# A change to a kernel

A Trainium2 kernel in Tile for eight cores. Each change is traced through the code before it is run; then its result is given, and at the end why.

## The inputs

From the reference program:

~~~python
kernel_name = 'mk_adaln_d1_jaxref_r4_500914'
~~~

The reference program's inputs, by name, type and shape, before any split over the cores:

~~~text
L0_attn_x: bfloat16 [4, 1024, 256]
L0_attn_norm_w: bfloat16 [256]
L0_attn_norm_b: bfloat16 [256]
L0_attn_in_proj_w: bfloat16 [256, 1024]
L0_attn_conv_w: bfloat16 [512, 4]
L0_attn_conv_b: bfloat16 [512]
L0_attn_x_proj_w: bfloat16 [512, 160]
L0_attn_dt_proj_w: bfloat16 [128, 512]
L0_attn_dt_proj_b: bfloat16 [512]
L0_attn_A_log: bfloat16 [512, 16]
L0_attn_D_param: bfloat16 [512]
L0_attn_out_proj_w: bfloat16 [512, 256]
L0_ffn_Wp1: bfloat16 [256, 128]
L0_ffn_bp1: bfloat16 [128]
L0_ffn_Wp2: bfloat16 [128, 8]
L0_ffn_bp2: bfloat16 [8]
L0_ffn_W1: bfloat16 [8, 256, 512]
L0_ffn_b1: bfloat16 [8, 512]
L0_ffn_W2: bfloat16 [8, 512, 256]
L0_ffn_b2: bfloat16 [8, 256]
L0_ffn_Wo: bfloat16 [256, 256]
L0_ffn_bo: bfloat16 [256]
L0_c: bfloat16 [4, 256]
L0_wmod: bfloat16 [256, 1536]
~~~

## The kernel

This version passes the check below. Parts that the changes do not touch are left out, as marked.

~~~python
import concourse.bass as bass
import concourse.tile as tile
from concourse import mybir
from concourse.libnrt import (
    PhysicalAddress,
    get_dma_mask_from_physical,
    logical_to_physical_core_id,
)
BF = mybir.dt.bfloat16
F32 = mybir.dt.float32
U32 = mybir.dt.uint32
ALU = mybir.AluOpType
AF = mybir.ActivationFunctionType
ET = mybir.EngineType
L = 1024
NS = 16
# ... lines 17 to 32 left out
def kernel(tc, ins, outs):
    nc = tc.nc
    out = outs[0]
    I = {k[3:]: v[tuple(slice(None) for _ in v.shape)] for k, v in ins.items()}
    pid = nc.partition_id()
    j = pid % 2
    from contextlib import ExitStack
    es = ExitStack()
    with es:
        cst = es.enter_context(tc.sbuf_pool(name="cst", bufs=1))
        dram = es.enter_context(
            tc.tile_pool(name="dram", bufs=1, space=bass.MemoryType.DRAM)
        )
        def T(shape, dt, name, pool=None):
            return (pool or cst).tile(shape, dt, name=name)
        yr = [T([128, 528], BF, "yr%d" % t) for t in range(2)]
        every = T([128, 7, 4, 256], BF, "every")
        xrv = [T([128, 512], BF, "xrv%d" % g) for g in range(2)]
        brv = [T([32, 512], BF, "brv%d" % g) for g in range(2)]
        xsn = [T([128, 512], BF, "xsn%d" % g) for g in range(2)]
        bsn = [T([32, 512], BF, "bsn%d" % g) for g in range(2)]
        cc = es.enter_context(
            tc.collective(
                replica_groups=[list(range(8))],
                shared_outs=[every[:], yr[0][:], yr[1][:]]
                + [a[:] for a in xrv]
                + [a[:] for a in brv],
                sems=8,
            )
        )
        sem_y = cc.sems[0:2]
        sem_x = cc.sems[2:4]
        sem_g = cc.sems[4:8]
        scp = es.enter_context(tc.sbuf_pool(name="scanc", bufs=1))
        sp = es.enter_context(tc.sbuf_pool(name="scan", bufs=3))
        head = tc.sbuf_pool(name="head", bufs=1)
        hp = head.__enter__()
        psw = es.enter_context(tc.psum_pool(name="psw", bufs=2))
        psh_cm = tc.psum_pool(name="psh", bufs=4)
        psh = psh_cm.__enter__()
        x_all = T([128, 8, 256], BF, "x_all")
        xsrc = I["attn_x"][0].rearrange("(t p) c -> p t c", p=128)
        cT = T([128, 2], BF, "cT", hp)
        nc.scalar.dma_start(out=cT[:], in_=I["c"][0].rearrange("(k p) -> p k", p=128))
        for a, b in ((0, 2), (2, 4), (4, 8)):
            nc.sync.dma_start(out=x_all[:, a:b, :], in_=xsrc[:, a:b, :])
# ... lines 79 to 90 stand in the diff
            .rearrange("o k -> (o k)")
            .unsqueeze(0)
            .to_broadcast([128, 1024]),
        )
        nc.sync.dma_start(out=wmod[:, :, 512:1536], in_=wmv[:, :, 512:1536])
        ident = T([128, 128], BF, "ident")
        nc.gpsimd.memset(ident[:], 1.0)
        nc.gpsimd.affine_select(
            out=ident[:],
            in_=ident[:],
            compare_op=ALU.is_equal,
            fill=0.0,
            base=0,
            pattern=[[-1, 128]],
            channel_multiplier=1,
        )
        mhalf = T([128, 8], F32, "mhalf")
        nc.gpsimd.memset(mhalf[:], -0.5)
        nw = T([128, 2], BF, "nw", hp)
        nb = T([128, 2], BF, "nb", hp)
        nc.gpsimd.dma_start(
            out=nw[:], in_=I["attn_norm_w"].rearrange("(k p) -> p k", p=128)
        )
        nc.gpsimd.dma_start(
            out=nb[:], in_=I["attn_norm_b"].rearrange("(k p) -> p k", p=128)
        )
        alog = T([128, 2, NS], BF, "alog", hp)
        nc.gpsimd.dma_start(
            out=alog[:], in_=I["attn_A_log"].rearrange("(k p) n -> p k n", p=128)
        )
        cb = T([128, 2], BF, "cb", hp)
        nc.gpsimd.dma_start(
            out=cb[:],
            in_=I["attn_conv_b"][bass.ds(j * 256, 256)].rearrange("(t p) -> p t", p=128),
        )
        xw = T([128, 2, 160], BF, "xw", hp)
        nc.sync.dma_start(
            out=xw[:],
            in_=I["attn_x_proj_w"][bass.ds(j * 256, 256), :].rearrange(
# ... lines 130 to 149 stand in the diff
                out=ow[:, 2 * h : 2 * h + 2, :],
                in_=owv[bass.ds(off, 256), :].rearrange("(t p) k -> p t k", p=128),
            )
        wp1 = T([128, 2, 128], BF, "wp1")
        nc.sync.dma_start(
            out=wp1[:], in_=I["ffn_Wp1"].rearrange("(k p) n -> p k n", p=128)
        )
        bp1 = T([128, 1], BF, "bp1")
        nc.sync.dma_start(out=bp1[:], in_=I["ffn_bp1"].rearrange("(p o) -> p o", o=1))
        wp2 = T([128, 8], BF, "wp2")
        nc.sync.dma_start(out=wp2[:], in_=I["ffn_Wp2"])
        bp2 = T([1, 8], BF, "bp2")
        nc.sync.dma_start(out=bp2[:], in_=I["ffn_bp2"].rearrange("(o e) -> o e", o=1))
        b1r = T([8, 512], BF, "b1r")
        nc.sync.dma_start(out=b1r[:], in_=I["ffn_b1"])
        b2r = T([8, 256], BF, "b2r")
        nc.sync.dma_start(out=b2r[:], in_=I["ffn_b2"])
        wo = T([128, 2, 256], BF, "wo")
        nc.sync.dma_start(
            out=wo[:], in_=I["ffn_Wo"].rearrange("(k p) n -> p k n", p=128)
        )
        bo = T([1, 256], BF, "bo")
        nc.sync.dma_start(out=bo[:], in_=I["ffn_bo"].rearrange("(o e) -> o e", o=1))
        one1 = T([1, 128], BF, "one1")
        nc.vector.memset(one1[:], 1.0)
        one1f = T([1, 1], F32, "one1f")
        nc.vector.memset(one1f[:], 1.0)
        epsc = T([128, 1], F32, "epsc")
        nc.vector.memset(epsc[:], 1e-5)
        onec = T([128, 1], F32, "onec")
# ... lines 180 to 248 stand in the diff
        nmr = T([128, 8], F32, "nmr", hp)
# ... lines 250 to 338 stand in the diff
        delta = T([128, 2, L], BF, "delta")
# ... lines 340 to 345 stand in the diff
            for k in range(2):
                pt = psw.tile([128, 512], BF, name="w")
                for t in range(4):
                    nc.tensor.transpose(
                        pt[:, 128 * t : 128 * t + 128],
# ... lines 351 to 391 stand in the diff
            for t in range(2):
# ... lines 393 to 405 stand in the diff
                for dst, src in ((xrv[g], xsn[g]), (brv[g], bsn[g])):
                    cc.remote_dma(
                        dst[:], src[:], remote_sem=sem_x[g], pid=pa.pnc,
                        routing_id=pa.rid, dma_engine_mask=mask,
                    )
                cc.wait_inc(
                    sem_x[g], 2 * bin(mask).count("1"), acquire=[xrv[g][:], brv[g][:]]
                )
# ... lines 414 to 421 stand in the diff
            for b in range(4):
                nc.tensor.transpose(
                    pbl[:, b, :],
# ... lines 425 to 440 stand in the diff
                du[:], delta[:, t, GS(g)], u[:, t, GS(g)], op=ALU.mult
            )
            pt = psw.tile([128, 512], BF, name="w")
            for b in range(4):
                nc.tensor.transpose(
                    pt[:, 128 * b : 128 * b + 128],
                    du[:, 128 * b : 128 * b + 128],
                    ident[:],
                )
# ... lines 450 to 456 stand in the diff
            nc.gpsimd.affine_select(
                out=diagB[:, n, 4 * g : 4 * g + 4, :],
                in_=Bl[:, 4 * g : 4 * g + 4, n : n + 1].to_broadcast([128, 4, 128]),
                compare_op=ALU.is_equal,
                fill=0.0,
                base=0,
                pattern=[[0, 4], [-1, 128]],
# ... lines 464 to 470 stand in the diff
        gb3 = T([128, 256], F32, "gb3")
        wog = T([128, 2, 256], BF, "wog")
        wp1f = T([128, 2, 128], F32, "wp1f")
        wp1a = T([128, 2, 128], F32, "wp1a")
        zeps = T([1, 2], F32, "zeps")
        nc.gpsimd.memset(zeps[:, 0:1], 0.0)
        nc.gpsimd.memset(zeps[:, 1:2], 1e-5)
        one1ff = T([1, 128], F32, "one1ff")
        nc.gpsimd.memset(one1ff[:], 1.0)
        wp2f = T([128, 8], F32, "wp2f")
        bp1f = T([128, 1], F32, "bp1f")
        bp2f = T([1, 8], F32, "bp2f")
# ... lines 483 to 501 stand in the diff
            nc.scalar.copy(out=bp1f[:], in_=bp1[:])
            nc.scalar.copy(out=bp2f[:], in_=bp2[:])
            for k in range(2):
                nc.scalar.activation(
                    wp1a[:, k, :], wp1[:, k, :], AF.Identity, scale=a2T[:, k : k + 1]
                )
            pcm = psw.tile([128, 128], F32, name="w")
            for k in range(2):
                nc.tensor.matmul(
                    pcm[:], onesm[:], wp1a[:, k, :], start=(k == 0), stop=(k == 1)
                )
            nc.vector.tensor_tensor(
                wp1a[:], wp1a[:], pcm[:].unsqueeze(1).to_broadcast([128, 2, 128]),
                op=ALU.subtract,
            )
            pb1 = psw.tile([128, 1], F32, name="w")
            for k in range(2):
                nc.tensor.matmul(
                    pb1[:], wp1f[:, k, :], sbT[:, k : k + 1], start=(k == 0), stop=(k == 1)
                )
            nc.vector.tensor_tensor(bp1f[:], bp1f[:], pb1[:], op=ALU.add)
        def pre3():
            nc.gpsimd.tensor_tensor(
                wog[:], wo[:], gb3[:].unsqueeze(1).to_broadcast([128, 2, 256]), op=ALU.mult
            )
            ptb = psw.tile([128, 6, 8], BF, name="w")
            for f in range(4):
                nc.tensor.transpose(
                    ptb[:, f, :], b1r[:, 128 * f : 128 * f + 128], ident[0:8, 0:8]
                )
            for f in range(2):
                nc.tensor.transpose(
                    ptb[:, 4 + f, :], b2r[:, 128 * f : 128 * f + 128], ident[0:8, 0:8]
                )
            nc.scalar.copy(out=b1T[:].rearrange("p e f -> p f e"), in_=ptb[:, 0:4, :])
            nc.scalar.copy(out=b2T[:].rearrange("p e f -> p f e"), in_=ptb[:, 4:6, :])
        def pre4():
            pbo = psw.tile([128, 256], F32, name="w")
            nc.tensor.matmul(pbo[:], one1[:], bo[:], start=True, stop=True)
            bob = T([128, 256], F32, "bob")
# ... lines 542 to 600 stand in the diff
        psy_cm = tc.psum_pool(name="psy", bufs=1, reuse_waits="tile")
        psy = psy_cm.__enter__()
        psb_cm = tc.psum_pool(name="psb", bufs=2, reuse_waits="tile")
        psb = psb_cm.__enter__()
        w1 = T([128, 8, 2, 512], BF, "w1", late)
        nc.sync.dma_start(
            out=w1[:], in_=I["ffn_W1"].rearrange("e (k p) f -> p e k f", p=128)
        )
        w2 = T([128, 8, 4, 256], BF, "w2", late)
        nc.sync.dma_start(
            out=w2[:], in_=I["ffn_W2"].rearrange("e (k p) f -> p e k f", p=128)
        )
        ygo = [T([128, 512], BF, "ygo%d" % t) for t in range(2)]
        ygs = [T([128, 528], BF, "ygs%d" % t) for t in range(2)]
        def lhs(dt, sl):
            return ygo[dt][:, sl] if dt < 2 else yr[dt - 2][:, sl]
        def lhs_last(dt):
            return (ygs[dt] if dt < 2 else yr[dt - 2])[:, 527:528]
        def po_acc(dt, first=False, last=False):
            for i in range(4):
                nc.tensor.matmul(
                    po[i // 2][:, i % 2, :],
                    lhs(dt, slice(128 * i, 128 * i + 128)),
                    owg[:, dt, :],
                    start=False,
                    stop=last and i % 2 == 1,
                )
        def po_init():
            for h in range(2):
                p = psw.tile([128, 2, 256], F32, name="w")
                po.append(p)
                for i in range(2):
                    nc.tensor.matmul(
                        p[:, i, :], ident[:], x_all[:, bass.ds(j * 4 + (2 * h + i), 1), :],
# ... lines 635 to 641 stand in the diff
                r = arm.logical % 8
                pa, mask = _peer(arm, r ^ 1)
                cc.remote_dma(
                    yr[t][:], ygs[t][:], remote_sem=sem_y[t], pid=pa.pnc,
                    routing_id=pa.rid, dma_engine_mask=mask,
                )
                cc.wait_inc(sem_y[t], bin(mask).count("1"), acquire=[yr[t][:]])
        ms_cm = tc.manual_schedule(
            engines={ET.Pool, ET.PE, ET.DVE, ET.Activation}
        )
        ms_cm.__enter__()
        LAG = 4
        DVE_N = (2, 6, 11, 25, 31)
        pys = [None, None]
        mms = {}
        def acc(s):
            t, n = divmod(s, NS)
            if n == 0:
                py = psy.tile([128, L], F32, name="py")
                pys[t] = py
                for g in range(2):
                    nc.tensor.matmul(
                        py[:, GS(g)], diagD[:, t, :], u[:, t, GS(g)], start=True, stop=False
                    )
            py = pys[t]
            for g in range(2):
                nc.tensor.matmul(
                    py[:, GS(g)], ident[:], mms[s][:, GS(g)],
                    start=False, stop=(n == NS - 1),
                )
        def gate(t):
            py = pys[t]
            nc.vector.tensor_tensor(
                ygs[t][:, 0:512],
                py[:, bass.ds(512 - j * 512, 512)],
                sres[:, t, bass.ds(512 - j * 512, 512)],
                op=ALU.mult,
            )
            nc.vector.tensor_tensor(
                ygs[t][:, 512:528], py[:, 1008:1024], sres[:, t, 1008:1024], op=ALU.mult
            )
            nc.vector.tensor_tensor(
                ygo[t][:],
                py[:, bass.ds(j * 512, 512)],
                sres[:, t, bass.ds(j * 512, 512)],
# ... lines 687 to 708 stand in the diff
                po_acc(0)
            if s == 21 + LAG:
                po_acc(2)
        for s in range(2 * NS):
            t, n = divmod(s, NS)
            dA = sp.tile([128, L], F32, name="dA")
            nc.scalar.activation(
                dA[:], delta[:, t, :], AF.Exp, scale=negA[:, t, n : n + 1]
            )
            last_dA = dA
            pbu = psb.tile([128, L], F32, name="pbu")
            for blk in range(8):
                nc.tensor.matmul(
                    pbu[:, 128 * blk : 128 * blk + 128],
                    duT[:, blk, 128 * t : 128 * t + 128],
                    diagB[:, n, blk, :],
                    start=True,
                    stop=True,
                )
            if s >= LAG:
                acc(s - LAG)
            hooks(s)
            hh = sp.tile([128, L], BF, name="hh", bufs=4)
            nc.vector.tensor_tensor_scan(
                out=hh[:],
                data0=dA[:],
                data1=pbu[:],
                initial=0.0,
                op0=ALU.mult,
                op1=ALU.add,
            )
            mm = sp.tile([128, L], BF, name="mm", bufs=5)
            mms[s] = mm
            eng = nc.vector if s in DVE_N else nc.gpsimd
            eng.tensor_tensor(mm[:], hh[:], crep[:, n, :], op=ALU.mult)
            if t == 0 and n + 3 < NS:
                diag(n + 3, 1)
            if s == 17 + LAG:
                exchange(0)
        for s in range(2 * NS - LAG, 2 * NS):
            acc(s)
        gate(1)
        exchange(1)
        ms_cm.__exit__(None, None, None)
        psb_cm.__exit__(None, None, None)
# ... lines 754 to 757 left out
        mt_cm = tc.manual_schedule(
            engines={ET.Pool, ET.PE, ET.DVE, ET.Activation}
        )
        mt_cm.__enter__()
        V = nc.vector
# ... lines 763 to 779 left out
        def warm2(n):
            w = ps2.tile([128, 512], F32, name="pF", bufs=3)
            for _ in range(n):
                nc.tensor.matmul(w[:], ident[:], u[:, 0, 0:512], start=True, stop=True)
# ... lines 784 to 786 left out
        for dt in (-2, -1, 0, 2, 1, 3):
            for k in range(2):
                ks = slice(128 * k, 128 * k + 128)
                if dt < 0:
                    l_ = x_all[:, 7, ks] if dt == -2 else gahl[:, ks]
                    r_ = ident[:, 127:128]
                else:
                    l_ = owg[:, dt, ks]
# ... lines 795 to 800 left out
        V.tensor_copy(out=xs_[:, :, 0], in_=plc[:])
        V.tensor_tensor(xs_[:, :, 1], xs_[:, :, 0], xs_[:, :, 0], op=ALU.mult)
# ... lines 803 to 812 left out
        def bn(i):
            V.bn_stats(out=st3[:, i, :], in_=po[i // 2][:, i % 2, :])
        def aggr(h):
            for i in (2 * h, 2 * h + 1):
                V.bn_aggr(out=mv3[:, i, :], in_=st3[:, i, :])
            hs = slice(2 * h, 2 * h + 2)
            V.tensor_scalar(rs3[:, hs], mv3[:, hs, 1], 1e-5, None, op0=ALU.add)
            nc.gpsimd.tensor_tensor(rs3[:, hs], rs3[:, hs], mhalf[:, hs], op=ALU.pow)
        def nmr3(h):
            hs = slice(2 * h, 2 * h + 2)
            V.scalar_tensor_tensor(
                nm3[:, hs], mv3[:, hs, 0], -1.0, rs3[:, hs], op0=ALU.mult, op1=ALU.mult
            )
        def nt_dve(i):
            V.tensor_scalar(
                nt[:, i, :], po[i // 2][:, i % 2, :], mv3[:, i, 0:1], rs3[:, i : i + 1],
                op0=ALU.subtract, op1=ALU.mult,
            )
        def nt_act(i):
            nc.scalar.activation(
                nt[:, i, :], po[i // 2][:, i % 2, :], AF.Identity,
                bias=nm3[:, i : i + 1], scale=rs3[:, i : i + 1],
            )
        def tr(h):
            p2 = ps2.tile([128, 2, 256], BF, name="pT", bufs=2)
            for i in range(2):
                for k in range(2):
                    nc.tensor.transpose(
                        p2[:, k, 128 * i : 128 * i + 128],
                        nt[:, 2 * h + i, 128 * k : 128 * k + 128],
                        ident[:],
                    )
            return p2
        def h2_evac(h, p2):
            tk = slice(256 * h, 256 * h + 256)
            V.tensor_scalar(
                h2T[:, 0, tk], p2[:, 0, :], a2T[:, 0:1], sbT[:, 0:1],
                op0=ALU.mult, op1=ALU.add,
            )
            nc.scalar.activation(
                h2T[:, 1, tk], p2[:, 1, :], AF.Identity, bias=sbT[:, 1:2], scale=a2T[:, 1:2]
            )
        def base_part(h):
            hs = slice(2 * h, 2 * h + 2)
            bv = base[:, hs, :]
            nc.gpsimd.tensor_tensor(
                bv, nt[:, hs, :], gba2[:].unsqueeze(1).to_broadcast([128, 2, 256]), op=ALU.mult
            )
            nc.gpsimd.tensor_tensor(
                bv, bv, bgs[:].unsqueeze(1).to_broadcast([128, 2, 256]), op=ALU.add
            )
        def base_add(h):
            bv = base[:, 2 * h : 2 * h + 2, :]
            V.tensor_tensor(bv, bv, po[h][:], op=ALU.add)
        bn(0)
        bn(1)
        V.tensor_copy(out=ms[:], in_=rt[:, 0:2])
        V.scalar_tensor_tensor(
            vr[:], ms[:, 0:1], ms[:, 0:1], ms[:, 1:2], op0=ALU.mult, op1=ALU.subtract
        )
        V.tensor_scalar(vr[:], vr[:], -1.0, 1e-5, op0=ALU.mult, op1=ALU.max)
        nc.gpsimd.tensor_tensor(vr[:], vr[:], mhalf[:, 0:1], op=ALU.pow)
# ... lines 875 to 879 left out
        nc.scalar.activation(gr[:], rt[:, 2:3], AF.Gelu, bias=bp1f[:], scale=vr[:])
# ... lines 881 to 886 left out
        V.tensor_copy(out=lg[:], in_=rt[0:1, 8:16])
        V.max(out=mx[:], in_=lg[:])
        V.max_index(out=ix[:], in_max=mx[:], in_values=lg[:])
# ... lines 890 to 901 left out
        def w1_part(h, f):
            tk = slice(256 * h, 256 * h + 256)
            pf = ps2.tile([128, 256], F32, name="pF", bufs=3)
            for k in range(2):
                nc.tensor.matmul(
                    pf[:],
                    w1[:, bass.ds(e_pe, 1), k, 128 * f : 128 * f + 128],
# ... lines 909 to 912 left out
            nc.scalar.activation(
                aT[:, f, tk], pf[:], AF.Gelu, bias=b1T[:, bass.ds(e_act, 1), f]
            )
        def w2_part(h):
            tk = slice(256 * h, 256 * h + 256)
            pq = ps2.tile([128, 2, 256], F32, name="pT", bufs=2)
            for f in range(4):
                for q in range(2):
                    nc.tensor.matmul(
                        pq[:, q, :],
                        w2[:, bass.ds(e_pe, 1), f, 128 * q : 128 * q + 128],
# ... lines 924 to 927 left out
            nc.scalar.activation(
                rT[:, 0, tk], pq[:, 0, :], AF.Identity, bias=b2T[:, bass.ds(e_act, 1), 0]
            )
            V.tensor_scalar(
                rT[:, 1, tk], pq[:, 1, :], b2T[:, bass.ds(e_dve, 1), 1], None, op0=ALU.add
            )
        ov = out.rearrange("b (s i p) c -> p (b s) i c", s=2, p=128)
        def gather(i):
            for arm in tc.SwitchCoreId([ET.Pool, ET.SP]):
# ... lines 937 to 956 left out
        def fin_part(h):
            for i in (2 * h, 2 * h + 1):
# ... lines 959 to 967 left out
                V.tensor_tensor(fin[i][:], pfin[:], base[:, i, :], op=ALU.add)
# ... lines 969 to 984 left out
~~~

## The check

Each version is built for the chip and then run in the instruction-level simulator with its race detector on. The run must end, and the outputs must be finite and agree with the reference within bounds. A version can fail by a data race, a semaphore race, a deadlock, NaN or inf, wrong values, a read of memory that it has not written, or a refusal by the build. The simulator fills memory that was never written with NaN and refuses most reads of bytes that still belong to an earlier tile. Tile gives a tile its slot at its first write; tiles of one tag take their slots in the order in which the code first writes them, while other ready work may be reordered; a deadlock over slots is found when the kernel is built.

## Change 1, to the kernel above

~~~diff
--- before.py
+++ after.py
@@ -79,12 +79,13 @@
         wmod = T([128, 2, 1536], BF, "wmod", hp)
         wmv = I["wmod"].rearrange("(k p) n -> p k n", p=128)
         nc.scalar.dma_start(out=wmod[:, :, 0:512], in_=wmv[:, :, 0:512])
-        in_w = T([128, 2, 512], BF, "in_w", hp)
+        in_w = T([128, 2, 256], BF, "in_w", hp)
+        in_wr = T([128, 2, 256], BF, "in_wr")
         iw = I["attn_in_proj_w"].rearrange("(k p) n -> p k n", p=128)
         cwr = T([128, 1024], BF, "cwr", hp)
         cwv = I["attn_conv_w"]
         HO = ((0, j * 256), (1, 256 - j * 256))
-        nc.sync.dma_start(out=in_w[:, :, 0:256], in_=iw[:, :, bass.ds(j * 256, 256)])
+        nc.sync.dma_start(out=in_w[:], in_=iw[:, :, bass.ds(j * 256, 256)])
         nc.sync.dma_start(
             out=cwr[:],
             in_=cwv[bass.ds(j * 256, 256), :]
@@ -130,20 +131,20 @@
                 "(t p) k -> p t k", p=128
             ),
         )
-        dtw = T([128, 256], BF, "dtw", hp)
+        dtw = T([128, 256], BF, "dtw")
         nc.sync.dma_start(out=dtw[:], in_=I["attn_dt_proj_w"])
         dtb = T([128, 2], BF, "dtb", hp)
         nc.sync.dma_start(
             out=dtb[:], in_=I["attn_dt_proj_b"].rearrange("(k p) -> p k", p=128)
         )
         nc.sync.dma_start(
-            out=in_w[:, :, 256:512], in_=iw[:, :, bass.ds(j * 256 + 512, 256)]
+            out=in_wr[:], in_=iw[:, :, bass.ds(j * 256 + 512, 256)]
         )
         dpar = T([128, 2], BF, "dpar", hp)
         nc.sync.dma_start(
             out=dpar[:], in_=I["attn_D_param"].rearrange("(k p) -> p k", p=128)
         )
-        ow = T([128, 4, 256], BF, "ow")
+        ow = T([128, 4, 256], BF, "ow", hp)
         owv = I["attn_out_proj_w"]
         for h, off in HO:
             nc.sync.dma_start(
@@ -180,69 +181,20 @@
         nc.vector.memset(onec[:], 1.0)
         onesm = T([128, 128], F32, "onesm")
         nc.gpsimd.memset(onesm[:], 1.0 / 256.0)
-        hnT = T([128, 2, 4 + L], BF, "hnT", hp)
+        hnT = T([128, 2, 4 + L], BF, "hnT")
         nc.vector.memset(hnT[:, :, 0:4], 0.0)
         csr = T([128, 2, 128], BF, "csr", hp)
-        with tc.manual_schedule(engines={ET.Activation}):
-            nc.scalar.activation(
-                csr[:], cT[:].unsqueeze(2).to_broadcast([128, 2, 128]), AF.Silu
-            )
-            nc.scalar.preload_act_table_set("natural_log_exp_and_others")
         a1 = T([128, 256], BF, "a1", hp)
         sa = T([128, 256], BF, "sa", hp)
-        def mod_mm(q):
-            pm = psw.tile([128, 512], F32, name="w")
-            for k in range(2):
-                nc.tensor.matmul(
-                    pm[:],
-                    csr[:, k, :],
-                    wmod[:, k, 512 * q : 512 * q + 512],
-                    start=(k == 0),
-                    stop=(k == 1),
-                )
-            return pm
-        pm = mod_mm(0)
-        def warmup(n):
-            warm = psh.tile([128, 512], F32, name="px")
-            for _ in range(n):
-                nc.tensor.matmul(
-                    warm[:], csr[:, 0, :], wmod[:, 0, 0:512], start=True, stop=True
-                )
-        warmup(6)
-        nc.vector.tensor_copy(out=sa[:], in_=pm[:, 0:256])
-        nc.vector.tensor_scalar(a1[:], pm[:, 256:512], 1.0, None, op0=ALU.add)
-        negA = T([128, 2, NS], F32, "negA")
-        nc.scalar.activation(negA[:], alog[:], AF.Exp)
-        nc.vector.tensor_scalar(negA[:], negA[:], -1.0, None, op0=ALU.mult)
-        ga = T([128, 256], F32, "ga")
-        gb = T([128, 256], F32, "gb")
+        ga = T([128, 256], F32, "ga", hp)
+        gb = T([128, 256], F32, "gb", hp)
         a2r = T([128, 256], F32, "a2r", hp)
         sbr = T([128, 256], F32, "sbr", hp)
         gtmp = T([128, 256], F32, "gtmp", hp)
         graw = T([128, 2, 256], F32, "graw", hp)
-        pm = mod_mm(1)
-        nc.scalar.copy(out=graw[:, 0, :], in_=pm[:, 0:256])
-        nc.scalar.copy(out=sbr[:], in_=pm[:, 256:512])
-        pm = mod_mm(2)
-        nc.scalar.activation(a2r[:], pm[:, 0:256], AF.Identity, bias=onec[:])
-        nc.scalar.copy(out=graw[:, 1, :], in_=pm[:, 256:512])
-        pcol = psw.tile([128, 2, 2], F32, name="w")
-        for q, base_c in ((0, 768), (1, 1024)):
-            for kc in range(2):
-                for k in range(2):
-                    c0 = base_c + 128 * kc
-                    nc.tensor.matmul(
-                        pcol[:, q, kc : kc + 1],
-                        wmod[:, k, c0 : c0 + 128],
-                        csr[:, k, 0:1],
-                        start=(k == 0),
-                        stop=(k == 1),
-                    )
         sbT = T([128, 2], F32, "sbT")
         a2T = T([128, 2], F32, "a2T")
-        nc.vector.tensor_copy(out=sbT[:], in_=pcol[:, 0, :])
-        nc.vector.tensor_scalar(a2T[:], pcol[:, 1, :], 1.0, None, op0=ALU.add)
-        warmup(14)
+        negA = T([128, 2, NS], F32, "negA")
         st = T([128, 8, 6], F32, "st", hp)
         mv = T([128, 8, 2], F32, "mv", hp)
         rs = T([128, 8], F32, "rs", hp)
@@ -250,89 +202,17 @@
         st2 = T([128, 8, 6], F32, "st2", hp)
         mv2 = T([128, 8, 2], F32, "mv2", hp)
         rs2 = T([128, 8], F32, "rs2", hp)
-        h_all = T([128, 8, 256], BF, "h_all")
+        nmr2 = T([128, 8], F32, "nmr2", hp)
+        h_all = T([128, 8, 256], BF, "h_all", hp)
         hn = T([128, 8, 256], BF, "hn", hp)
-        def ln_stats(src, st, mv, rs, ts):
-            a, b = ts[0], ts[-1] + 1
-            for t in ts:
-                nc.vector.bn_stats(out=st[:, t, :], in_=src(t))
-            for t in ts:
-                nc.vector.bn_aggr(out=mv[:, t, :], in_=st[:, t, :])
-            nc.vector.tensor_scalar(rs[:, a:b], mv[:, a:b, 1], 1e-5, None, op0=ALU.add)
-            nc.gpsimd.tensor_tensor(rs[:, a:b], rs[:, a:b], mhalf[:, a:b], op=ALU.pow)
-        def ln_stats_act(src, st, mv, rs, ts):
-            a, b = ts[0], ts[-1] + 1
-            for t in ts:
-                nc.vector.bn_stats(out=st[:, t, :], in_=src(t))
-            for t in ts:
-                nc.vector.bn_aggr(out=mv[:, t, :], in_=st[:, t, :])
-            nc.scalar.activation(rs[:, a:b], mv[:, a:b, 1], AF.Ln, bias=epsc[:])
-            nc.scalar.activation(rs[:, a:b], rs[:, a:b], AF.Exp, scale=-0.5)
-        G = [list(range(0, 4)), list(range(4, 8))]
-        def ts_dve(dst, src, mv, rs, t):
-            nc.vector.tensor_scalar(
-                dst[:, t, :],
-                src[:, t, :],
-                mv[:, t, 0:1],
-                rs[:, t : t + 1],
-                op0=ALU.subtract,
-                op1=ALU.mult,
-            )
-        def modul(g):
-            hv = h_all[:, 4 * g : 4 * g + 4, :]
-            nc.vector.tensor_tensor(
-                hv, hv, a1[:].unsqueeze(1).to_broadcast([128, 4, 256]), op=ALU.mult
-            )
-            nc.vector.tensor_tensor(
-                hv, hv, sa[:].unsqueeze(1).to_broadcast([128, 4, 256]), op=ALU.add
-            )
-        ln_stats_act(lambda t: x_all[:, t, :], st, mv, rs, G[0])
-        for t in G[0]:
-            ts_dve(h_all, x_all, mv, rs, t)
-        modul(0)
-        ln_stats_act(lambda t: h_all[:, t, :], st2, mv2, rs2, G[0])
-        for t in G[0]:
-            ts_dve(hn, h_all, mv2, rs2, t)
-        ln_stats_act(lambda t: x_all[:, t, :], st, mv, rs, G[1])
-        nc.vector.scalar_tensor_tensor(
-            nmr[:, 4:8], mv[:, 4:8, 0], -1.0, rs[:, 4:8], op0=ALU.mult, op1=ALU.mult
-        )
-        for t in G[1]:
-            nc.scalar.activation(
-                h_all[:, t, :],
-                x_all[:, t, :],
-                AF.Identity,
-                bias=nmr[:, t : t + 1],
-                scale=rs[:, t : t + 1],
-            )
-        modul(1)
-        ln_stats_act(lambda t: h_all[:, t, :], st2, mv2, rs2, G[1])
-        for t in G[1]:
-            ts_dve(hn, h_all, mv2, rs2, t)
         Wf = T([128, 4, 2, 256], BF, "Wf", hp)
-        for t in range(2):
-            osl = slice(128 * t, 128 * t + 128)
-            cwt = cwr[:, 512 * t : 512 * t + 512].rearrange("p (o k) -> p k o", k=4)
-            for k in range(2):
-                nc.gpsimd.tensor_tensor(
-                    Wf[:, :, k, osl],
-                    in_w[:, k, osl].unsqueeze(1).to_broadcast([128, 4, 128]),
-                    cwt,
-                    op=ALU.mult,
-                )
         nwf = T([128, 2], F32, "nwf", hp)
         nbf = T([128, 2], F32, "nbf", hp)
         cbf = T([128, 2], F32, "cbf", hp)
-        dtbf = T([128, 2], F32, "dtbf", hp)
+        dtbf = T([128, 2], F32, "dtbf")
         dparf = T([128, 2], F32, "dparf", hp)
-        nc.vector.tensor_copy(out=nwf[:], in_=nw[:])
-        nc.vector.tensor_copy(out=nbf[:], in_=nb[:])
-        nc.vector.tensor_copy(out=cbf[:], in_=cb[:])
-        nc.vector.tensor_copy(out=dtbf[:], in_=dtb[:])
-        nc.vector.tensor_copy(out=dparf[:], in_=dpar[:])
         u = T([128, 2, L], BF, "u")
         sres = T([128, 2, L], BF, "sres")
-        drT = T([128, L], BF, "drT", hp)
         BCT = T([32, L], BF, "BCT", hp)
         Bl = T([128, 8, NS], BF, "Bl")
         cdram = dram.tile([16, L], BF, name="cdram")
@@ -340,6 +220,70 @@
         duT = T([128, 8, 256], BF, "duT")
         crep = T([128, NS, L], BF, "crep", scp)
         diagB = T([128, NS, 8, 128], BF, "diagB", scp)
+        diagD = T([128, 2, 128], BF, "diagD")
+        V = nc.vector
+        def mod_mm(q):
+            pm = psw.tile([128, 512], F32, name="w")
+            for k in range(2):
+                nc.tensor.matmul(
+                    pm[:],
+                    csr[:, k, :],
+                    wmod[:, k, 512 * q : 512 * q + 512],
+                    start=(k == 0),
+                    stop=(k == 1),
+                )
+            return pm
+        def warmup(n):
+            warm = psh.tile([128, 512], F32, name="px")
+            for _ in range(n):
+                nc.tensor.matmul(
+                    warm[:], csr[:, 0, :], wmod[:, 0, 0:512], start=True, stop=True
+                )
+        def bn_head(src, st, t):
+            V.bn_stats(out=st[:, t, :], in_=src[:, t, :])
+        def ag_head(st, mv, ts):
+            for t in ts:
+                V.bn_aggr(out=mv[:, t, :], in_=st[:, t, :])
+        def rstd_head(mv, rs, g):
+            gs = slice(4 * g, 4 * g + 4)
+            nc.scalar.activation(rs[:, gs], mv[:, gs, 1], AF.Ln, bias=epsc[:])
+            nc.scalar.activation(rs[:, gs], rs[:, gs], AF.Exp, scale=-0.5)
+        def nmr_head(mv, rs, nm, g):
+            gs = slice(4 * g, 4 * g + 4)
+            V.scalar_tensor_tensor(
+                nm[:, gs], mv[:, gs, 0], -1.0, rs[:, gs], op0=ALU.mult, op1=ALU.mult
+            )
+        def ts_on(eng, dst, src, mv, rs, t):
+            eng.tensor_scalar(
+                dst[:, t, :],
+                src[:, t, :],
+                mv[:, t, 0:1],
+                rs[:, t : t + 1],
+                op0=ALU.subtract,
+                op1=ALU.mult,
+            )
+        def ts_act(dst, src, nm, rs, t):
+            nc.scalar.activation(
+                dst[:, t, :], src[:, t, :], AF.Identity,
+                bias=nm[:, t : t + 1], scale=rs[:, t : t + 1],
+            )
+        def modul(g):
+            hv = h_all[:, 4 * g : 4 * g + 4, :]
+            V.tensor_tensor(
+                hv, hv, a1[:].unsqueeze(1).to_broadcast([128, 4, 256]), op=ALU.mult
+            )
+            V.tensor_tensor(
+                hv, hv, sa[:].unsqueeze(1).to_broadcast([128, 4, 256]), op=ALU.add
+            )
+        def conv_fold(t, k):
+            osl = slice(128 * t, 128 * t + 128)
+            cwt = cwr[:, 512 * t : 512 * t + 512].rearrange("p (o k) -> p k o", k=4)
+            nc.gpsimd.tensor_tensor(
+                Wf[:, :, k, osl],
+                in_w[:, k, osl].unsqueeze(1).to_broadcast([128, 4, 128]),
+                cwt,
+                op=ALU.mult,
+            )
         def GS(g):
             return slice(512 * g, 512 * g + 512)
         def transposes(g):
@@ -351,41 +295,40 @@
                         hn[:, 4 * g + t, 128 * k : 128 * k + 128],
                         ident[:],
                     )
-                nc.scalar.activation(
-                    hnT[:, k, 4 + 512 * g : 4 + 512 * g + 512],
-                    pt[:],
-                    AF.Identity,
-                    bias=nbf[:, k : k + 1],
-                    scale=nwf[:, k : k + 1],
-                )
+                o = hnT[:, k, 4 + 512 * g : 4 + 512 * g + 512]
+                if k == 0:
+                    nc.scalar.activation(
+                        o, pt[:], AF.Identity, bias=nbf[:, k : k + 1], scale=nwf[:, k : k + 1]
+                    )
+                else:
+                    V.tensor_scalar(
+                        o, pt[:], nwf[:, k : k + 1], nbf[:, k : k + 1],
+                        op0=ALU.mult, op1=ALU.add,
+                    )
         def in_proj(g, t):
-            if True:
-                px = psh.tile([128, 512], F32, name="px")
-                for k in range(2):
-                    for tap in range(4):
-                        o = 1 + tap + 512 * g
-                        nc.tensor.matmul(
-                            px[:],
-                            Wf[:, tap, k, 128 * t : 128 * t + 128],
-                            hnT[:, k, o : o + 512],
-                            start=(k == 0 and tap == 0),
-                            stop=(k == 1 and tap == 3),
-                        )
-                nc.scalar.activation(
-                    u[:, t, GS(g)], px[:], AF.Silu, bias=cbf[:, t : t + 1]
-                )
-        def res_proj(g):
-            for t in range(2):
-                px = psh.tile([128, 512], F32, name="px")
-                for k in range(2):
+            px = psh.tile([128, 512], F32, name="px")
+            for k in range(2):
+                for tap in range(4):
+                    o = 1 + tap + 512 * g
                     nc.tensor.matmul(
                         px[:],
-                        in_w[:, k, 256 + 128 * t : 384 + 128 * t],
-                        hnT[:, k, 4 + 512 * g : 516 + 512 * g],
-                        start=(k == 0),
-                        stop=(k == 1),
-                    )
-                nc.scalar.activation(sres[:, t, GS(g)], px[:], AF.Silu)
+                        Wf[:, tap, k, 128 * t : 128 * t + 128],
+                        hnT[:, k, o : o + 512],
+                        start=(k == 0 and tap == 0),
+                        stop=(k == 1 and tap == 3),
+                    )
+            nc.scalar.activation(u[:, t, GS(g)], px[:], AF.Silu, bias=cbf[:, t : t + 1])
+        def res_proj(g, t):
+            px = psw.tile([128, 512], F32, name="w")
+            for k in range(2):
+                nc.tensor.matmul(
+                    px[:],
+                    in_wr[:, k, 128 * t : 128 * t + 128],
+                    hnT[:, k, 4 + 512 * g : 516 + 512 * g],
+                    start=(k == 0),
+                    stop=(k == 1),
+                )
+            nc.scalar.activation(sres[:, t, GS(g)], px[:], AF.Silu)
         pdc = {}
         def x_proj(g):
             pd = psh.tile([128, 512], F32, name="pd", bufs=1)
@@ -393,13 +336,13 @@
                 nc.tensor.matmul(
                     pd[:], xw[:, t, 0:128], u[:, t, GS(g)], start=(t == 0), stop=(t == 1)
                 )
-            nc.vector.tensor_copy(out=xsn[g][:], in_=pd[:])
+            V.tensor_copy(out=xsn[g][:], in_=pd[:])
             pc = psh.tile([32, 512], F32, name="pc", bufs=1)
             for t in range(2):
                 nc.tensor.matmul(
                     pc[:], xw[:, t, 128:160], u[:, t, GS(g)], start=(t == 0), stop=(t == 1)
                 )
-            nc.vector.tensor_copy(out=bsn[g][:], in_=pc[:])
+            nc.scalar.copy(out=bsn[g][:], in_=pc[:])
             for arm in tc.SwitchCoreId([ET.Pool]):
                 r = arm.logical % 8
                 pa, mask = _peer(arm, r ^ 1)
@@ -414,8 +357,8 @@
             pdc[g] = (pd, pc)
         def x_sum(g):
             pd, pc = pdc[g]
-            nc.vector.tensor_tensor(drT[:, GS(g)], pd[:], xrv[g][:], op=ALU.add)
-            nc.vector.tensor_tensor(BCT[:, GS(g)], pc[:], brv[g][:], op=ALU.add)
+            V.tensor_tensor(xrv[g][:], pd[:], xrv[g][:], op=ALU.add)
+            V.tensor_tensor(BCT[:, GS(g)], pc[:], brv[g][:], op=ALU.add)
             nc.sync.dma_start(out=cdram[:, GS(g)], in_=BCT[16:32, GS(g)])
         def b_part(g):
             pbl = psw.tile([128, 4, 32], BF, name="w")
@@ -425,16 +368,15 @@
                     BCT[:, 512 * g + 128 * b : 512 * g + 128 * b + 128],
                     ident[0:32, 0:32],
                 )
-            nc.vector.tensor_copy(out=Bl[:, 4 * g : 4 * g + 4, :], in_=pbl[:, :, 0:16])
-        def dt_part(g):
-            for t in range(2):
-                pz = psh.tile([128, 512], F32, name="px")
-                nc.tensor.matmul(
-                    pz[:], dtw[:, 128 * t : 128 * t + 128], drT[:, GS(g)], start=True, stop=True
-                )
-                nc.scalar.activation(
-                    delta[:, t, GS(g)], pz[:], AF.Softplus, bias=dtbf[:, t : t + 1]
-                )
+            V.tensor_copy(out=Bl[:, 4 * g : 4 * g + 4, :], in_=pbl[:, :, 0:16])
+        def dt_part(t, g, pool, name):
+            pz = pool.tile([128, 512], F32, name=name)
+            nc.tensor.matmul(
+                pz[:], dtw[:, 128 * t : 128 * t + 128], xrv[g][:], start=True, stop=True
+            )
+            nc.scalar.activation(
+                delta[:, t, GS(g)], pz[:], AF.Softplus, bias=dtbf[:, t : t + 1]
+            )
         def du_part(t, g, eng):
             du = sp.tile([128, 512], BF, name="mm", bufs=5)
             eng.tensor_tensor(
@@ -450,7 +392,7 @@
             o = duT[:, 4 * g : 4 * g + 4, 128 * t : 128 * t + 128]
             i_ = pt[:].rearrange("p (b d) -> p b d", b=4)
             if t == 0:
-                nc.vector.tensor_copy(out=o, in_=i_)
+                V.tensor_copy(out=o, in_=i_)
             else:
                 nc.scalar.copy(out=o, in_=i_)
         def diag(n, g):
@@ -464,7 +406,7 @@
                 channel_multiplier=1,
             )
         owg = T([128, 4, 256], BF, "owg")
-        gahs = []
+        gah = T([128, 4, 256], BF, "gah")
         gahl = T([128, 256], BF, "gahl")
         gba2 = T([128, 256], F32, "gba2")
         bgs = T([128, 256], F32, "bgs")
@@ -483,19 +425,6 @@
         b1T = T([128, 8, 4], F32, "b1T")
         b2T = T([128, 8, 2], F32, "b2T")
         po = []
-        def pre0():
-            gah = T([128, 4, 256], BF, "gah")
-            gahs.append(gah)
-            nc.gpsimd.tensor_tensor(
-                gah[:],
-                h_all[:, bass.ds(j * 4, 4), :],
-                ga[:].unsqueeze(1).to_broadcast([128, 4, 256]),
-                op=ALU.mult,
-            )
-        def pre1():
-            nc.gpsimd.tensor_tensor(
-                owg[:], ow[:], ga[:].unsqueeze(1).to_broadcast([128, 4, 256]), op=ALU.mult
-            )
         def pre2():
             nc.scalar.copy(out=wp1f[:], in_=wp1[:])
             nc.scalar.copy(out=wp2f[:], in_=wp2[:])
@@ -542,59 +471,130 @@
             nc.scalar.copy(out=bob[:], in_=pbo[:])
             nc.gpsimd.tensor_tensor(bob[:], bob[:], gb3[:], op=ALU.mult)
             nc.gpsimd.tensor_tensor(bgs[:], bgs[:], bob[:], op=ALU.add)
-        for q, dst in ((0, ga), (1, gb)):
+        def gate_vec(q, dst):
             g_ = graw[:, q, :]
-            nc.vector.tensor_scalar(gtmp[:], g_, 0.0, 2.0, op0=ALU.is_ge, op1=ALU.mult)
-            nc.vector.scalar_tensor_tensor(
-                dst[:], g_, -1.0, g_, op0=ALU.mult, op1=ALU.max
-            )
-            nc.vector.tensor_scalar(dst[:], dst[:], 0.25, None, op0=ALU.max)
-            nc.vector.scalar_tensor_tensor(
+            V.tensor_scalar(gtmp[:], g_, 0.0, 2.0, op0=ALU.is_ge, op1=ALU.mult)
+            V.scalar_tensor_tensor(dst[:], g_, -1.0, g_, op0=ALU.mult, op1=ALU.max)
+            V.tensor_scalar(dst[:], dst[:], 0.25, None, op0=ALU.max)
+            V.scalar_tensor_tensor(
                 dst[:], gtmp[:], -1.0, dst[:], op0=ALU.add, op1=ALU.mult
             )
-        nc.gpsimd.tensor_tensor(gba2[:], gb[:], a2r[:], op=ALU.mult)
-        nc.gpsimd.tensor_tensor(bgs[:], gb[:], sbr[:], op=ALU.mult)
-        nc.gpsimd.tensor_tensor(gahl[:], h_all[:, 7, :], ga[:], op=ALU.mult)
-        ms_cm = tc.manual_schedule(engines={ET.Activation, ET.Pool})
+        ms_cm = tc.manual_schedule(
+            engines={ET.Pool, ET.PE, ET.DVE, ET.Activation}
+        )
         ms_cm.__enter__()
+        nc.scalar.activation(
+            csr[:], cT[:].unsqueeze(2).to_broadcast([128, 2, 128]), AF.Silu
+        )
+        nc.scalar.preload_act_table_set("natural_log_exp_and_others")
+        pm = mod_mm(0)
+        warmup(5)
+        for t in range(4):
+            bn_head(x_all, st, t)
+        ag_head(st, mv, range(4))
+        rstd_head(mv, rs, 0)
+        V.tensor_copy(out=sa[:], in_=pm[:, 0:256])
+        V.tensor_scalar(a1[:], pm[:, 256:512], 1.0, None, op0=ALU.add)
+        for t in range(4):
+            ts_on(V, h_all, x_all, mv, rs, t)
+        modul(0)
+        for t in range(4):
+            bn_head(h_all, st2, t)
+        ag_head(st2, mv2, range(4))
+        nc.scalar.activation(negA[:], alog[:], AF.Exp)
+        for k in range(2):
+            conv_fold(0, k)
+        for k in range(2):
+            conv_fold(1, k)
+        pm = mod_mm(1)
+        nc.scalar.copy(out=graw[:, 0, :], in_=pm[:, 0:256])
+        nc.scalar.copy(out=sbr[:], in_=pm[:, 256:512])
+        pm = mod_mm(2)
+        nc.scalar.activation(a2r[:], pm[:, 0:256], AF.Identity, bias=onec[:])
+        nc.scalar.copy(out=graw[:, 1, :], in_=pm[:, 256:512])
+        rstd_head(mv2, rs2, 0)
+        pcol = psw.tile([128, 2, 2], F32, name="w")
+        for q, base_c in ((0, 768), (1, 1024)):
+            for kc in range(2):
+                for k in range(2):
+                    c0 = base_c + 128 * kc
+                    nc.tensor.matmul(
+                        pcol[:, q, kc : kc + 1],
+                        wmod[:, k, c0 : c0 + 128],
+                        csr[:, k, 0:1],
+                        start=(k == 0),
+                        stop=(k == 1),
+                    )
+        warmup(12)
+        for t in range(4, 8):
+            bn_head(x_all, st, t)
+        ag_head(st, mv, range(4, 8))
+        rstd_head(mv, rs, 1)
+        V.tensor_scalar(negA[:], negA[:], -1.0, None, op0=ALU.mult)
+        V.tensor_copy(out=nwf[:], in_=nw[:])
+        V.tensor_copy(out=nbf[:], in_=nb[:])
+        for t in range(4):
+            ts_on(V, hn, h_all, mv2, rs2, t)
+        nmr_head(mv, rs, nmr, 1)
+        for t in (4, 5):
+            ts_act(h_all, x_all, nmr, rs, t)
+        ts_on(nc.gpsimd, h_all, x_all, mv, rs, 7)
+        ts_on(V, h_all, x_all, mv, rs, 6)
         transposes(0)
-        warmup(3)
+        modul(1)
+        for t in range(4, 8):
+            bn_head(h_all, st2, t)
+        ag_head(st2, mv2, range(4, 8))
+        rstd_head(mv2, rs2, 1)
+        V.tensor_copy(out=cbf[:], in_=cb[:])
+        V.tensor_copy(out=dtbf[:], in_=dtb[:])
+        V.tensor_copy(out=dparf[:], in_=dpar[:])
+        nmr_head(mv2, rs2, nmr2, 1)
+        ts_act(hn, h_all, nmr2, rs2, 6)
+        ts_on(nc.gpsimd, hn, h_all, mv2, rs2, 7)
+        for t in (4, 5):
+            ts_on(V, hn, h_all, mv2, rs2, t)
         in_proj(0, 0)
+        in_proj(0, 1)
+        V.tensor_copy(out=sbT[:], in_=pcol[:, 0, :])
+        V.tensor_scalar(a2T[:], pcol[:, 1, :], 1.0, None, op0=ALU.add)
         transposes(1)
-        in_proj(0, 1)
         x_proj(0)
-        res_proj(0)
         in_proj(1, 0)
         in_proj(1, 1)
+        gate_vec(0, ga)
         x_sum(0)
         b_part(0)
-        for n in range(8):
+        for n in range(10):
             diag(n, 0)
         x_proj(1)
-        res_proj(1)
-        dt_part(0)
-        du_part(0, 0, nc.vector)
-        for n in range(8, 12):
-            diag(n, 0)
+        gab = ga[:].unsqueeze(1).to_broadcast([128, 4, 256])
+        V.tensor_tensor(owg[:], ow[:], gab, op=ALU.mult)
+        dt_part(0, 0, psh, "px")
+        du_part(0, 0, V)
         x_sum(1)
-        dt_part(1)
+        dt_part(0, 1, psh, "px")
         b_part(1)
         for n in range(NS):
             nc.sync.dma_start(
                 out=crep[:, n, :], in_=cdram[n : n + 1, :].to_broadcast([128, L])
             )
-        du_part(0, 1, nc.vector)
+        for t in range(2):
+            V.tensor_scalar(
+                diagD[:, t, :], ident[:], dparf[:, t : t + 1], None, op0=ALU.mult
+            )
+        du_part(0, 1, V)
         for n in range(3):
             diag(n, 1)
-        for n in range(12, NS):
+        for n in range(10, NS):
             diag(n, 0)
+        V.tensor_tensor(gah[:], h_all[:, bass.ds(j * 4, 4), :], gab, op=ALU.mult)
+        V.tensor_tensor(gahl[:], h_all[:, 7, :], ga[:], op=ALU.mult)
+        gate_vec(1, gb)
+        V.tensor_scalar(gb3[:], gb[:], 0.3, None, op0=ALU.mult)
+        V.tensor_tensor(gba2[:], gb[:], a2r[:], op=ALU.mult)
+        V.tensor_tensor(bgs[:], gb[:], sbr[:], op=ALU.mult)
         ms_cm.__exit__(None, None, None)
-        nc.vector.tensor_scalar(gb3[:], gb[:], 0.3, None, op0=ALU.mult)
-        diagD = T([128, 2, 128], BF, "diagD")
-        for t in range(2):
-            nc.vector.tensor_scalar(
-                diagD[:, t, :], ident[:], dparf[:, t : t + 1], None, op0=ALU.mult
-            )
         psh_cm.__exit__(None, None, None)
         head.__exit__(None, None, None)
         late = es.enter_context(tc.sbuf_pool(name="late", bufs=1, reuse_waits="tile"))
@@ -635,7 +635,7 @@
                         start=(i == 0), stop=False
                     )
                     nc.tensor.matmul(
-                        p[:, i, :], ident[:], gahs[0][:, 2 * h + i, :], start=False, stop=False
+                        p[:, i, :], ident[:], gah[:, 2 * h + i, :], start=False, stop=False
                     )
         def exchange(t):
             for arm in tc.SwitchCoreId([ET.Pool]):
@@ -687,22 +687,26 @@
                 op=ALU.mult,
             )
         def hooks(s):
+            if s == 2:
+                for g in range(2):
+                    dt_part(1, g, psw, "w")
             if s == 5:
                 du_part(1, 0, nc.vector)
             if s == 6:
                 du_part(1, 1, nc.vector)
             if s == 8:
+                res_proj(0, 0)
+                res_proj(0, 1)
+                res_proj(1, 0)
+                res_proj(1, 1)
+            if s == 10:
                 pre2()
-            if s == 9:
+            if s == 11:
                 pre3()
-            if s == 10:
+            if s == 12:
                 pre4()
-            if s == 17:
-                pre0()
             if s == 15 + LAG:
                 gate(0)
-            if s == 16 + LAG:
-                pre1()
             if s == 19 + LAG:
                 po_init()
             if s == 20 + LAG:
~~~

### Trace

1. Hunks in order.
- `in_w` is split into `in_w` [128,2,256] in `hp` and `in_wr` [128,2,256] in `cst`.
- `dtw`, `hnT` and `dtbf` move to `cst`; `ow`, `ga`, `gb` and `h_all` move to `hp`; `nmr2` is new in `hp`; `drT` goes; `diagD` is declared earlier.
- The head's emission moves into one `manual_schedule` over Pool, PE, DVE and Activation, with helpers defined first.
- `transposes` evacuates k=1 on DVE; `res_proj(g, t)` uses psw tag `w`; `x_proj` copies `bsn` on ScalarE; `x_sum` writes `xrv[g]` in place; `dt_part` takes t, a pool and a tag.
- `pre0` and `pre1` become DVE work in the head: `gah` and `owg`. `gahs[0]` becomes `gah`.
- Hooks: s=2 runs `dt_part(1, g, psw, "w")`, s=8 runs four `res_proj`, and `pre2..4` move to s=10, 11, 12.

2. Is there space? `cst` per partition gains `in_wr` 1024, `dtw` 512, `hnT` 2·1028·2 = 4112 and a few bytes. It loses `ow` 2048, `ga`+`gb` 2048 and `h_all` 4096, so it shrinks by about 2.5 KB. `hp` gains 2048+2048+4096 and loses 1024+512+4112+2048, about +0.5 KB. The sum falls. In PSUM, psw 2 + `px` 4 + `pd` 1 + `pc` 1 = 8 banks, unchanged; in the scan it is psw 2 + psy 2 + psb 4 = 8.

3. Does anything read an `hp` tile after `head.__exit__`? `ow` is read only for `owg`, `h_all` last for `gah` and `gahl`, `ga` for those three, `gb`, `a2r` and `sbr` for `gb3`, `gba2` and `bgs`, and `dparf` for `diagD`. All precede `ms_cm.__exit__`. The scan hooks read `xrv`, `dtw`, `dtbf`, `in_wr`, `hnT`, `a2T`, `sbT`, `gb3` and `bgs`, all in `cst`. No printed line reads a dead tile. Lines 754–757 and others of the tail are left out.

4. Does each reader find its writer? `nmr[:,4:8]` is written by `nmr_head(mv, rs, nmr, 1)` before `ts_act` of 4 and 5; tiles 6 and 7 of `h_all` come from DVE and Pool. `modul(1)` then covers 4..7. `hn` 0..3 is on DVE, 6 on ScalarE, 7 on Pool, 4 and 5 on DVE: all eight are written. `nmr2` is read only at column 6, inside 4:8. `cbf` precedes `in_proj(0,0)`, `nwf` and `nbf` precede `transposes(0)`. `in_proj(0,t)` reads `hnT` columns 1..515, of which 0..3 are zeroed and 4..515 written; `in_proj(1,t)` reads 513..1027, written by both transposes. These are complete.

5. psw in the head, with every engine's order fixed. Tag `w` is first written as pm0, pm1, pm2, `pcol`, then pt(k=0) and pt(k=1) of `transposes(0)`. There are two slots.
- pm0 takes slot 0 and pm1 slot 1. pm2 needs a release: pm0 by `sa` and `a1` on DVE, which come after `bn_head` and `ag_head` and wait on nothing of PE but pm0. pm1 is released by the ScalarE copies `graw[:,0]` and `sbr`.
- `pcol` takes the other slot. Its readers are `V.tensor_copy(out=sbT[:], ...)` and the `a2T` line, which stand in the code after `in_proj(0, 1)`.
- pt(k=0) takes pm2's slot, freed by `a2r` and `graw[:,1]` on ScalarE.
- Suspicion: pt(k=1) is evacuated by `V.tensor_scalar(o, pt[:], ...)`, which precedes `sbT` in DVE order. If pt(k=1) had to inherit `pcol`'s slot, PE would wait for DVE's `sbT`, and DVE would wait at the k=1 evacuation for PE: a cycle.

6. Must it inherit that slot? Tile allocates from a pool of free slots, not by rotation. pt(k=0) is read only by the ScalarE activation for k=0. Before it on ScalarE stand `rstd_head(mv, rs, 1)` and `ts_act` of 4 and 5, which need DVE's `ag_head` and `nmr_head`, both ahead of the k=1 evacuation. So ScalarE reaches it, pt(k=0) is released, and pt(k=1) takes that same slot while `pcol` still holds the other. PE proceeds, DVE evacuates, and reaches `sbT`. With a free pool there is no cycle; with strict rotation there would be. This is the narrowest place.

7. The rest of the head, for order cycles. PE waits at `transposes(0)` for `hn` 0..3, which DVE writes before `h_all` 6. DVE's `modul(1)` waits for Pool's tile 7 and ScalarE's 4 and 5, none of which wait on later DVE work. Pool's first tasks, `conv_fold`, need only DMAs. Pool's tile 7 of `hn` needs `rstd_head(mv2, rs2, 1)`, and ScalarE is free to issue that after the k=0 evacuation. `transposes(1)` then finds `pcol` released.

8. The exchanges. `x_proj(0)`: DVE fills `xsn[0]`, ScalarE `bsn[0]`, Pool sends and waits. DVE reaches `x_sum(0)` after `gate_vec(0, ga)`, then `b_part(0)`, whose PE transposes stand after `in_proj(1,1)`. Pool's `diag(0..9, 0)` wait for `Bl`, then Pool serves `x_proj(1)`. `pd` and `pc` have one slot each, and `x_sum(0)` reads them before `x_proj(1)` on PE and DVE. Both peers run the same order, and in it each group's send comes before the accesses that wait for the peer's data of that group, so no loop closes. Counts in `wait_inc` are untouched: two transfers of `bin(mask).count("1")` each.

9. Is in-place `xrv[g]` raced? Each g receives one remote write, acquired by `wait_inc(..., acquire=[xrv[g][:], brv[g][:]])`. The DVE add follows, then the `dt_part` matmuls read it; no second remote write to `xrv` is printed. The add has one PSUM input, which VectorE allows; both SBUF views coincide exactly. The dtype stays BF, as with `drT`.

10. Operand legality. Pool's new `tensor_scalar` calls take `x_all` or `h_all`, `mv` and `rs`, all in SBUF. DVE's k=1 evacuation reads BF from PSUM and writes SBUF. DVE's `gah` uses `bass.ds(j * 4, 4)`; `gate` already indexes by j on DVE. The Trainium skill's PSUM page bars GpSimd from PSUM, and no new Pool operand is there.

11. The scan by trips. At s=2, PE writes two pz tiles in psw; `delta[:,1,:]` is finished by ScalarE well before `du_part(1,0)` at s=5 and dA at s=16. At s=8, four `res_proj` tiles share two slots; each is freed by its Silu on ScalarE, whose preceding dA(8) needs scan 5, whose pbu(5) PE issued earlier. So PE stalls but advances. `sres` is first read by `gate(0)` at s=19. `pre2` at s=10 uses pcm and pb1, freed on DVE; `pre3` and `pre4` at 11 and 12 free theirs on ScalarE. `po_init` at s=23 then takes both slots, with no later printed user of psw in the scan. At s=31, `diag` adds nothing since t=1; `acc(27)` is as before.

12. Values. `gate_vec` repeats the old formula; `gah`, `owg`, `gahl`, `gba2`, `bgs` and `gb3` carry the same products. `diag` covers group 0 as 0..9 and 10..15, and group 1 as 0..2 plus `n + 3`. Slices of `in_wr` by 128·t match the former 256+128·t.

13. Weighing: the only candidate failure is the slot cycle of step 5, as D at build. The riskiest new access is DVE's read of pt(k=1) with `pcol` unread. What closes it is the ScalarE k=0 activation releasing pt(k=0) into the free pool. Races, stale reads and value faults were not found. The forecast is a pass, with a remaining risk of deadlock.

Verdict before the run: it passes the check (chance of passing: 71 in 100).

### Result

The version passed the check.

## Why change 1 passed

A near version produced NaN or inf:

~~~text
concourse.bass_interp.WorkerFailure: Worker process crashed during simulation: 7 (exit code 1), 8 (exit code 1)
Worker 7 raised bass_rust.NonfiniteError: dt.bfloat16@delta_235_set:[[2048, 128], [1, 1024]]_acted has 1 nonfinite elements, 0.000762939453125%
(The other workers' errors are in this exception's `raised`, and on stderr.)
~~~

From that version to this one:

~~~diff
--- before.py
+++ after.py
@@ -531,4 +531,5 @@
         ag_head(st, mv, range(4, 8))
         rstd_head(mv, rs, 1)
+        V.tensor_scalar(negA[:], negA[:], -1.0, None, op0=ALU.mult)
         V.tensor_copy(out=nwf[:], in_=nw[:])
         V.tensor_copy(out=nbf[:], in_=nb[:])
~~~

The near version broke at a sign. The rewrite removes the old pair `nc.scalar.activation(negA[:], alog[:], AF.Exp)` and its negation from the early code and emits the two again far apart, on ScalarE and on VectorE. Between them stand the `conv_fold` calls, `mod_mm(1)`, `mod_mm(2)`, `pcol` and the second group's statistics. `V.tensor_scalar(negA[:], negA[:], -1.0, None, op0=ALU.mult)` keeps the kernel right. By the code, the scan computes `dA` as `AF.Exp` of `delta` with `scale=negA[:, t, n : n + 1]`, so a negative scale makes `dA` a decay.

The near version lacks only that line, so `negA` holds the positive exponential and `dA` grows with `delta`. The message names an activated `delta` of 128 by 1024 elements with one nonfinite: 1 of 131,072 is the printed 0.000762939453125%. That is the shape and row step of `delta[:, t, :]`, which in the printed lines only the `dA` activation reads. The two versions differ only in the sign of its scale, so the nonfinite element comes from that exponential under a positive scale; the message does not print the instruction or the value.

The order of the two writes follows from emission: Tile tracks the accesses of `negA` and orders the exponential, the negation and the scan's reads.

The slot order of `psw` in the head also held: the pass shows no deadlock.

On a chip. No chip run of this version is shown, and a pass in the simulator leaves that open.

The trace in hindsight. The forecast was right, but no step traced `negA`. Step 12, "Values", lists the gate vectors, `diag` and `in_wr` and leaves out the negation that the near version shows to be decisive. Step 13 calls the slot cycle "the only candidate failure" without having checked that the negation was emitted again. It was, so this version does not have the near version's fault, but the trace did not establish that.

Step 8 is false in "Pool sends and waits": `cc.wait_inc` without blocking executes nothing and holds no engine; this core's later accesses of `xrv[g]` and `brv[g]` wait.

Steps 5 and 6 decided the forecast on slots. The pass settles that open doubt: no cycle was found at build. Step 3 noted that lines 754–757 and other tail lines were left out.

To carry over. When a rewrite of a section splits a two-step value such as an exponential and its negation, check that every removed write to that tile is emitted again before its first read.
